# Phase C: the low-part subtractions for the 1x1 convolution inputs and the normalised features moved from GpSimd to VectorE

A Trainium2 kernel in raw Bass, reviewed for correctness before it was run.

## The reference

~~~python
import numpy as np
import jax
import jax.numpy as jnp
def _softmax(x, axis=-1):
    return jax.nn.softmax(x, axis=axis)
def _gelu(x):
    return jax.nn.gelu(x, approximate=True)
def _silu(x):
    return jax.nn.silu(x)
def _sigmoid(x):
    return jax.nn.sigmoid(x)
def _layernorm(x, axis=-1, eps=1e-05):
    m = jnp.mean(x, axis=axis, keepdims=True)
    v = jnp.var(x, axis=axis, keepdims=True)
    return (x - m) / jnp.sqrt(v + eps)
def _scatter_add(tgt, idx, src, axis=0):
    return tgt.at[idx].add(src)
def _segment_sum(src, seg, n):
    return jax.ops.segment_sum(src, seg, n)
kernel_name = 'mk_conv_preact_d2_conv_nchw512_r2_31fa46'
def setup_inputs(seed: int=0):
    np.random.seed(seed)
    _w = jnp.asarray
    def _rec_inputs():
        import jax
        import jax.numpy as jnp
        _gk = jax.random.key(seed)
        x = -0.0003929 + 0.9999 * jax.random.normal(jax.random.fold_in(_gk, 1), (8, 256, 32, 32), jnp.float32)
        return x
    x = _rec_inputs()
    def _L0_conv_setup():
        import jax, jax.numpy as jnp
        import numpy as np
        from jax import lax
        K = 5
        WIN = (1, 1, K, K)
        PAD = ((0, 0), (0, 0), (K // 2, K // 2), (K // 2, K // 2))
        T_POOL = 0.9
        def _conv(x, w, b, pad, dil=(1, 1), groups=1):
            y = lax.conv_general_dilated(x, w, (1, 1), pad, rhs_dilation=dil, dimension_numbers=('NCHW', 'OIHW', 'NCHW'), feature_group_count=groups)
            return y + b[None, :, None, None]
        def _cbs(x, w, b):
            return jax.nn.silu(_conv(x, w, b, ((0, 0), (0, 0))))
        def _maxpool(x):
            return lax.reduce_window(x, -jnp.inf, lax.max, WIN, (1, 1, 1, 1), PAD)
        def _sumpool(x):
            return lax.reduce_window(x, 0.0, lax.add, WIN, (1, 1, 1, 1), PAD)
        def _tmaxavg(x):
            return T_POOL * _maxpool(x) + (1.0 - T_POOL) * (_sumpool(x) / (K * K))
        def _rwpool(x):
            c = lax.stop_gradient(jnp.max(x))
            e = jnp.exp(x - c)
            return _sumpool(e * x) / (_sumpool(e) + 1e-06)
        key = jax.random.key(seed)
        ks = jax.random.split(key, 16)
        B, C1, H, W = (8, 256, 32, 32)
        c_ = C1 // 2
        c4 = c_ * 4
        C2 = 256
        f32 = jnp.float32
        def w(k, shape):
            return jax.random.normal(k, shape, f32) * 0.02
        return {'x': jax.random.normal(ks[0], (B, C1, H, W), f32), 'w_sta': w(ks[1], (c_, C1, 1, 1)), 'b_sta': jnp.zeros((c_,), f32), 'w_cv1': w(ks[2], (C2, c4, 1, 1)), 'b_cv1': jnp.zeros((C2,), f32), 'w_cv2': w(ks[3], (C2, c4, 1, 1)), 'b_cv2': jnp.zeros((C2,), f32), 'w_cvend': w(ks[4], (C2, c4, 1, 1)), 'b_cvend': jnp.zeros((C2,), f32), 'w_dwh': w(ks[5], (c4, 1, 1, 3)), 'b_dwh': jnp.zeros((c4,), f32), 'w_dwv': w(ks[6], (c4, 1, 3, 1)), 'b_dwv': jnp.zeros((c4,), f32), 'w_ddwh': w(ks[7], (c4, 1, 1, 3)), 'b_ddwh': jnp.zeros((c4,), f32), 'w_ddwv': w(ks[8], (c4, 1, 3, 1)), 'b_ddwv': jnp.zeros((c4,), f32), 'w_c1': w(ks[9], (c4, c4, 1, 1)), 'b_c1': jnp.zeros((c4,), f32)}
    _L0_conv_all = _L0_conv_setup()
    _L0_conv_in = {k: v for k, v in _L0_conv_all.items() if k in ('w_sta', 'b_sta', 'w_cv1', 'b_cv1', 'w_cv2', 'b_cv2', 'w_cvend', 'b_cvend', 'w_dwh', 'b_dwh', 'w_dwv', 'b_dwv', 'w_ddwh', 'b_ddwh', 'w_ddwv', 'b_ddwv', 'w_c1', 'b_c1')}
    del _L0_conv_all
    def _L1_conv_setup():
        import jax, jax.numpy as jnp
        import numpy as np
        DIM = 256
        key = jax.random.key(seed)
        k1, k2, k3 = jax.random.split(key, 3)
        x = jax.random.normal(k1, (4, DIM, 32, 32), dtype=jnp.float32)
        w1 = jax.random.normal(k2, (DIM, DIM), dtype=jnp.float32) * DIM ** (-0.5)
        w2 = jax.random.normal(k3, (DIM, DIM), dtype=jnp.float32) * DIM ** (-0.5)
        return {'x': x, 'w1': w1, 'w2': w2}
    _L1_conv_all = _L1_conv_setup()
    _L1_conv_in = {k: v for k, v in _L1_conv_all.items() if k in ('w1', 'w2')}
    del _L1_conv_all
    return {'x': x, 'L0_conv_w_sta': _L0_conv_in['w_sta'], 'L0_conv_b_sta': _L0_conv_in['b_sta'], 'L0_conv_w_cv1': _L0_conv_in['w_cv1'], 'L0_conv_b_cv1': _L0_conv_in['b_cv1'], 'L0_conv_w_cv2': _L0_conv_in['w_cv2'], 'L0_conv_b_cv2': _L0_conv_in['b_cv2'], 'L0_conv_w_cvend': _L0_conv_in['w_cvend'], 'L0_conv_b_cvend': _L0_conv_in['b_cvend'], 'L0_conv_w_dwh': _L0_conv_in['w_dwh'], 'L0_conv_b_dwh': _L0_conv_in['b_dwh'], 'L0_conv_w_dwv': _L0_conv_in['w_dwv'], 'L0_conv_b_dwv': _L0_conv_in['b_dwv'], 'L0_conv_w_ddwh': _L0_conv_in['w_ddwh'], 'L0_conv_b_ddwh': _L0_conv_in['b_ddwh'], 'L0_conv_w_ddwv': _L0_conv_in['w_ddwv'], 'L0_conv_b_ddwv': _L0_conv_in['b_ddwv'], 'L0_conv_w_c1': _L0_conv_in['w_c1'], 'L0_conv_b_c1': _L0_conv_in['b_c1'], 'L1_conv_w1': _L1_conv_in['w1'], 'L1_conv_w2': _L1_conv_in['w2']}
def reference(x, L0_conv_w_sta, L0_conv_b_sta, L0_conv_w_cv1, L0_conv_b_cv1, L0_conv_w_cv2, L0_conv_b_cv2, L0_conv_w_cvend, L0_conv_b_cvend, L0_conv_w_dwh, L0_conv_b_dwh, L0_conv_w_dwv, L0_conv_b_dwv, L0_conv_w_ddwh, L0_conv_b_ddwh, L0_conv_w_ddwv, L0_conv_b_ddwv, L0_conv_w_c1, L0_conv_b_c1, L1_conv_w1, L1_conv_w2):
    import jax
    import jax.numpy as jnp
    def _L0_conv_ref(x, w_sta, b_sta, w_cv1, b_cv1, w_cv2, b_cv2, w_cvend, b_cvend, w_dwh, b_dwh, w_dwv, b_dwv, w_ddwh, b_ddwh, w_ddwv, b_ddwv, w_c1, b_c1):
        import jax, jax.numpy as jnp
        import numpy as np
        from jax import lax
        K = 5
        WIN = (1, 1, K, K)
        PAD = ((0, 0), (0, 0), (K // 2, K // 2), (K // 2, K // 2))
        T_POOL = 0.9
        def _conv(x, w, b, pad, dil=(1, 1), groups=1):
            y = lax.conv_general_dilated(x, w, (1, 1), pad, rhs_dilation=dil, dimension_numbers=('NCHW', 'OIHW', 'NCHW'), feature_group_count=groups)
            return y + b[None, :, None, None]
        def _cbs(x, w, b):
            return jax.nn.silu(_conv(x, w, b, ((0, 0), (0, 0))))
        def _maxpool(x):
            return lax.reduce_window(x, -jnp.inf, lax.max, WIN, (1, 1, 1, 1), PAD)
        def _sumpool(x):
            return lax.reduce_window(x, 0.0, lax.add, WIN, (1, 1, 1, 1), PAD)
        def _tmaxavg(x):
            return T_POOL * _maxpool(x) + (1.0 - T_POOL) * (_sumpool(x) / (K * K))
        def _rwpool(x):
            c = lax.stop_gradient(jnp.max(x))
            e = jnp.exp(x - c)
            return _sumpool(e * x) / (_sumpool(e) + 1e-06)
        x_aux = _cbs(x, w_sta, b_sta)
        y1 = [x_aux]
        y2 = [x_aux]
        for _ in range(3):
            y1.append(_tmaxavg(y1[-1]))
            y2.append(_rwpool(y2[-1]))
        y = jnp.concatenate([_cbs(jnp.concatenate(y1, 1), w_cv1, b_cv1), _cbs(jnp.concatenate(y2, 1), w_cv2, b_cv2)], 1)
        C = y.shape[1]
        a = _conv(y, w_dwh, b_dwh, ((0, 0), (1, 1)), groups=C)
        a = _conv(a, w_dwv, b_dwv, ((1, 1), (0, 0)), groups=C)
        a = _conv(a, w_ddwh, b_ddwh, ((0, 0), (2, 2)), dil=(1, 2), groups=C)
        a = _conv(a, w_ddwv, b_ddwv, ((2, 2), (0, 0)), dil=(2, 1), groups=C)
        a = _conv(a, w_c1, b_c1, ((0, 0), (0, 0)))
        return _cbs(y * a, w_cvend, b_cvend)
    def _L1_conv_ref(x, w1, w2):
        import jax, jax.numpy as jnp
        import numpy as np
        DIM = 256
        b, c, h, w = x.shape
        scale = c ** (-0.5)
        f = x.reshape(b, c, h * w).transpose(0, 2, 1)
        q = jnp.einsum('bnc,dc->bnd', f, w1)
        attn = jnp.einsum('bnd,bmd->bnm', q, f) * scale
        attn = jax.nn.softmax(attn, axis=-1)
        v = jnp.einsum('bnc,dc->bnd', f, w2)
        mixed = jnp.einsum('bnm,bmd->bnd', attn, v)
        return mixed.transpose(0, 2, 1).reshape(b, c, h, w)
    def _gn(v, G=32, eps=1e-05):
        B_, C_, H_, W_ = v.shape
        g = v.reshape(B_, G, C_ // G, H_, W_)
        m = jnp.mean(g, axis=(2, 3, 4), keepdims=True)
        s = jnp.var(g, axis=(2, 3, 4), keepdims=True)
        return ((g - m) / jnp.sqrt(s + eps)).reshape(v.shape)
    def _ln_c(v, eps=1e-06):
        m = jnp.mean(v, axis=1, keepdims=True)
        s = jnp.var(v, axis=1, keepdims=True)
        return (v - m) / jnp.sqrt(s + eps)
    def _ln_t(v, eps=1e-05):
        m = jnp.mean(v, axis=-1, keepdims=True)
        s = jnp.var(v, axis=-1, keepdims=True)
        return (v - m) / jnp.sqrt(s + eps)
    def _to_tokens(v):
        B_, C_, H_, W_ = v.shape
        return v.reshape(B_, C_, H_ * W_).transpose(0, 2, 1)
    def _from_tokens(t, like):
        B_, C_, H_, W_ = like.shape
        return t.transpose(0, 2, 1).reshape(B_, C_, H_, W_)
    x = x + _L0_conv_ref(_gn(x), L0_conv_w_sta, L0_conv_b_sta, L0_conv_w_cv1, L0_conv_b_cv1, L0_conv_w_cv2, L0_conv_b_cv2, L0_conv_w_cvend, L0_conv_b_cvend, L0_conv_w_dwh, L0_conv_b_dwh, L0_conv_w_dwv, L0_conv_b_dwv, L0_conv_w_ddwh, L0_conv_b_ddwh, L0_conv_w_ddwv, L0_conv_b_ddwv, L0_conv_w_c1, L0_conv_b_c1)
    x = x + _L1_conv_ref(_gn(x), L1_conv_w1, L1_conv_w2)
    return x
_drawn_inputs = setup_inputs
def setup_inputs(seed=0):
    import zlib
    import numpy as np
    out = dict(_drawn_inputs(seed))
    spreads = {'L0_conv_b_sta': (0.0, 0.8),
     'L0_conv_b_cv1': (0.0, 0.8),
     'L0_conv_b_cv2': (0.0, 0.8),
     'L0_conv_b_cvend': (0.0, 2.0),
     'L0_conv_b_dwh': (0.0, 2.0),
     'L0_conv_b_dwv': (0.0, 0.8),
     'L0_conv_b_ddwh': (0.0, 0.8),
     'L0_conv_b_ddwv': (0.0, 0.8),
     'L0_conv_b_c1': (0.0, 0.8)}
    factors = {'L0_conv_w_sta': 8.0,
     'L0_conv_w_cv1': 8.0,
     'L0_conv_w_cv2': 8.0,
     'L0_conv_w_cvend': 8.0,
     'L0_conv_w_dwh': 8.0,
     'L0_conv_w_dwv': 8.0,
     'L0_conv_w_ddwh': 8.0,
     'L0_conv_w_ddwv': 8.0,
     'L0_conv_w_c1': 8.0,
     'L1_conv_w1': 30.069,
     'L1_conv_w2': 5.953}
    for name, (base, spread) in spreads.items():
        noise = np.random.default_rng([zlib.crc32(name.encode()), seed]).standard_normal(out[name].shape)
        drawn = base * np.exp(spread * noise) if base else spread * noise
        out[name] = jnp.asarray(drawn.astype(out[name].dtype))
    for name, factor in factors.items():
        out[name] = (out[name] * factor).astype(out[name].dtype)
    return out
~~~

## The kernel before

This version passed the check below.

Parts that the change does not touch are left out, as marked.

~~~python
import concourse.bass as bass
from concourse import mybir
from contextlib import ExitStack
F32 = mybir.dt.float32
F32R = mybir.dt.float32r
ALU = mybir.AluOpType
ACT = mybir.ActivationFunctionType
AX = mybir.AxisListType.X
RMAX = bass.bass_isa.ReduceOp.max
P = 128
B = 8
C = 256
CT = C // P
H = W = 32
N = H * W
HALF = 512
C4 = 512
KT = C4 // P
LEVELS = 3
WP = W + 4
GROUP = C // 32
T_POOL = 0.9
K2 = 25
LOWEST = -3.4028235e38
STAGES = 4
COLUMNS = {"b_sta": 1, "b_cv1": CT, "b_cv2": CT, "b_cvend": CT, "b_c1": KT,
           "taps": STAGES * KT * 3, "b_taps": STAGES * KT}
SPLIT = {"w1": (CT, C), "w2": (CT, C), "cvend": (KT, C), "c1": (KT, C4), "cv2": (KT, C)}
EXP_LN, SILU = "natural_log_exp_and_others", "silu_and_others"
# ... lines 30 to 42 left out
MIX = 8
# ... lines 44 to 47 left out
class Chain:
    def __init__(self, ctx, nc):
        def sb(name, shape):
            return ctx.enter_context(nc.sbuf_tensor(name, shape, F32))
        def counted(name, per):
            return Signal(ctx.enter_context(nc.semaphore("chain_" + name)), per)
# ... lines 54 to 67 left out
        self.borders = ctx.enter_context(nc.semaphore("chain_borders"))
        self.gate = ctx.enter_context(nc.semaphore("chain_gate"))
        self.n_borders = 2 + 2
    def borrow(self, ctx):
        def sb(name, shape):
            return ctx.enter_context(self.nc.sbuf_tensor(name, shape, F32))
# ... lines 74 to 79 left out
    def set_sum_borders(self):
        self.nc.gpsimd.memset(self.zero[:, :, :], 0.0).then_inc(self.borders, 1)
        self.nc.gpsimd.memset(self.tall_sum[:, :, :], 0.0).then_inc(self.borders, 1)
    def set_max_borders(self):
        self.nc.vector.memset(self.pairs[:, :, :], LOWEST).then_inc(self.borders, 1)
# ... lines 85 to 97 left out
    def turned_lo(self, dve, i, level, slot, hi, lo):
        wait(dve, self.hi_done, i, level + 1)
        self.nc.vector.tensor_tensor(lo, slot, hi.bitcast(F32), ALU.subtract).then_inc(self.lo_done.sem, 1)
    def box_sums_start(self, pool, i, level):
        wait(pool, self.zeroed, i, 1 + level)
        own = Steps(pool, self.summed, i, 6 * level)
        sa = self.sum_a[:, :].rearrange("p (h w) -> p h w", w=WP - 2)
# ... lines 105 to 107 left out
        self.add(own, self.sum_rows(), self.tall_sum[:, 0:H + 2], self.tall_sum[:, 1:H + 3])
    def box_sums_end(self, pool, i, level):
        own = Steps(pool, self.summed, i, 6 * level + 4)
        sv = self.sum_rows()
# ... lines 112 to 160 left out
class Pooled:
    ORDER = (0, 2, 1, 3)
    def __init__(self, ctx, nc, levels, chain):
        self.nc, self.chain = nc, chain
        self.second = ctx.enter_context(nc.sbuf_tensor("pooled", [P, N], F32))
        self.shared = ctx.enter_context(nc.sbuf_tensor("q_all", [P, KT, N], F32R))
        self.other = None
        self.second_in = Signal(ctx.enter_context(nc.semaphore("pooled_second_in")), 16)
        self.others_in = Signal(ctx.enter_context(nc.semaphore("pooled_others_in")), 16)
        self.stored = [ctx.enter_context(nc.semaphore(f"stored{u}")) for u in range(2)]
        self.hi_done = Signal(ctx.enter_context(nc.semaphore("pooled_hi")), KT)
        self.lo_done = Signal(ctx.enter_context(nc.semaphore("pooled_lo")), KT)
# ... lines 173 to 189 left out
    def split_lo(self, dve, i, n):
        k = self.ORDER[n]
        wait(dve, self.hi_done, i, n + 1)
        self.nc.vector.tensor_tensor(image2d(self.lo(k)), self.raw(k), image2d(self.hi(k)).bitcast(F32),
                                     ALU.subtract).then_inc(self.lo_done.sem, 1)
def phase_a(nc, x, w, consts, keep, levels, rmc, box, chain, pooled):
    with ExitStack() as ctx:
        def sb(name, shape, dt=F32):
            return ctx.enter_context(nc.sbuf_tensor(name, shape, dt))
        def sem(name):
            return ctx.enter_context(nc.semaphore(name))
# ... lines 201 to 216 left out
        ps = ctx.enter_context(nc.psum_tensor("ps_a", [P, 2, N], F32))
        ps_mean = ctx.enter_context(nc.psum_tensor("ps_mean", [P, HALF], F32))
        ps_var = ctx.enter_context(nc.psum_tensor("ps_var", [P, HALF], F32))
# ... lines 220 to 317 left out
        @block.gpsimd
        def _(pool):
            nc.gpsimd.memset(keep["minus_half"][:, :], -0.5).then_inc(rstd_done, 1)
            chain.set_sum_borders()
            pool.wait_ge(rstd_done, 1)
            def inverse_deviations(g):
                pool.wait_ge(eps_done, g + 1)
                nc.gpsimd.tensor_tensor(rstd[:, of_group(g)], spread[:, of_group(g)], keep["minus_half"][:, of_group(g)],
                                        ALU.pow).then_inc(rstd_done, 1)
            def low_parts(names):
                for k in names:
                    pool.wait_ge(split_done, list(SPLIT).index(k) + 1)
                    nc.gpsimd.tensor_tensor(keep[k + "_lo"][:, :, :], raw[k], keep[k + "_hi"][:, :, :].bitcast(F32),
                                            ALU.subtract).then_inc(low_done, 1)
            inverse_deviations(0)
            low_parts(("w1", "w2"))
            inverse_deviations(1)
            chain.box_sums_start(pool, 0, 0)
            low_parts(("cvend", "c1", "cv2"))
        @block.vector
        def _(dve):
# ... lines 339 to 343 left out
            def deviations(g):
# ... lines 345 to 350 left out
                dve.wait_ge(mv_done, (g + 1) * group * CT)
                nc.vector.tensor_tensor(dev[:, part], mv[:, part, 0], ps_mean[:, part], ALU.subtract).then_inc(dev_done, 1)
                dve.wait_ge(dev_done, 3 * g + 1)
                nc.vector.tensor_tensor(dev[:, part], dev[:, part], dev[:, part], ALU.mult).then_inc(dev_done, 1)
# ... lines 355 to 397 left out
def box_sum(nc, pe, box, out, hi, lo, lo_ready):
    rows, bank = P // W, HALF // W
    started = set()
    for part in (hi, lo):
        if part is lo:
            pe.wait_ge(*lo_ready)
        for k in range(N // P):
            first, end = max(rows * k - 2, 0), min(rows * k + rows + 2, H)
            for b in range(first // bank, (end - 1) // bank + 1):
                r0, r1 = max(first, b * bank), min(end, (b + 1) * bank)
                c0 = (r0 - (rows * k - 2)) * W
                last = nc.tensor.matmul(out[:, r0 * W:r1 * W], part[:, k * P:(k + 1) * P],
                                        box[:, c0:c0 + (r1 - r0) * W], start=(b not in started),
                                        stop=(part is lo and k == N // P - 1), skip_group_check=True)
                started.add(b)
    return last
def phase_b(nc, keep, levels, rmc, box, chain, pooled):
    with ExitStack() as ctx:
        def sb(name, shape, dt=F32):
            return ctx.enter_context(nc.sbuf_tensor(name, shape, dt))
        def sem(name):
            return ctx.enter_context(nc.semaphore("b_" + name))
# ... lines 420 to 433 left out
        ps_t = ctx.enter_context(nc.psum_tensor("ps_t", [P, 2, N], F32))
        ps_e = ctx.enter_context(nc.psum_tensor("ps_e", [P, N], F32))
        ps_ey = ctx.enter_context(nc.psum_tensor("ps_ey", [P, N], F32))
# ... lines 437 to 525 left out
        def _(act):
# ... lines 527 to 550 left out
            def step(level, q, h, u, m, behind, ahead, final):
# ... lines 552 to 554 left out
                if ahead:
                    product_hi(q + u, 1 - u)
                if m == B - 2 and not final:
                    chain.zero_next(act, level + 1)
            nc.scalar.preload_act_table_set(EXP_LN)
            act.wait_ge(eps_set, 1)
            images(act, head, step, lambda level, q, final: None)
        @block.gpsimd
        def _(pool):
            def e_low(q, u):
                pool.wait_ge(e_hi_done, q * 2 + u + 1)
                nc.gpsimd.tensor_tensor(e_lo[:, u], e[:, u], e_hi[:, u].bitcast(F32), ALU.subtract).then_inc(e_lo_done, 1)
            def product_low(q, u):
                pool.wait_ge(ey_hi_done, q * 2 + u + 1)
                nc.gpsimd.tensor_tensor(ey_lo[:, u], ey[:, u], ey_hi[:, u].bitcast(F32), ALU.subtract).then_inc(ey_lo_done, 1)
            def head(level, final):
                pool.wait_ge(tile_max_done, level + 1)
                pool.sem_inc(gate, 1)
                nc.gpsimd.partition_all_reduce(batch_max[:, :], tile_max[:, :], P, RMAX).then_inc(batch_max_done, 1)
                e_low(level * (B // 2), 0)
                e_low(level * (B // 2), 1)
                product_low(level * (B // 2), 0)
            def step(level, q, h, u, m, behind, ahead, final):
# ... lines 578 to 581 left out
                if m == 0:
                    chain.box_sums_end(pool, 0, level)
                if m == B - 2 and not final:
                    chain.box_sums_start(pool, 0, level + 1)
            pool.sem_inc(ey_lo_done, 2)
            nc.gpsimd.memset(eps[:, :], 1e-6).then_inc(eps_set, 1)
            images(pool, head, step, lambda level, q, final: None)
        @block.vector
        def _(dve):
# ... lines 591 to 600 left out
            def improve(q, u):
                n = q * 2 + u
                dve.wait_ge(newton_done, n * 2 + 3)
                nc.vector.scalar_tensor_tensor(newton[:, u], newton[:, u], 2.0, r[:, u], ALU.subtract, ALU.mult).then_inc(newton_done, 1)
            def divide(q, u):
                n = q * 2 + u
# ... lines 607 to 618 left out
            def step(level, q, h, u, m, behind, ahead, final):
# ... lines 620 to 625 left out
                if m == 0:
                    chain.column_maxima(dve, 0, level)
                if behind and not final:
                    maximum(q - 1 + u, h - 1 + u, 1 - u)
                if m == B - 3:
                    chain.mixture_of_sums(dve, level)
            def tail(level, q, final):
                divide(q - 1, 1)
                if not final:
                    maximum(q - 1, B // 2 - 1, 1)
            dve.sem_inc(ey_done, 2)
# ... lines 637 to 640 left out
def kept_tensors(ctx, nc):
    shapes = {"ident": [P, P], "group": [P, P], "cv1": [P, KT, C],
              "columns": [P, sum(COLUMNS.values())], "minus_half": [P, B * CT]}
    keep = {k: ctx.enter_context(nc.sbuf_tensor("k_" + k, v, F32)) for k, v in shapes.items()}
    at = 0
    for k, n in COLUMNS.items():
        keep[k] = keep["columns"][:, at:at + n]
        at += n
    keep["taps"] = keep["taps"].rearrange("p (s t k) -> p s t k", s=STAGES, t=KT)
    keep["b_taps"] = keep["b_taps"].rearrange("p (s t) -> p s t", s=STAGES)
    for k, (tiles, cols) in SPLIT.items():
        for part in ("_hi", "_lo"):
            keep[k + part] = ctx.enter_context(nc.sbuf_tensor("k_" + k + part, [P, tiles, cols], F32R))
# ... lines 654 to 670 left out
TILES = N // P
BEFORE = KT * STAGES - TILES
TURN_AT, BOX_AT = 1, TILES - 2
ORDER = (2, 3, 0, 1)
def phase_c(nc, x, out, keep, levels, box, chain, pooled):
    with ExitStack() as ctx:
        def sb(name, shape, dt=F32):
            return ctx.enter_context(nc.sbuf_tensor(name, shape, dt))
        def signal(name, per, credit=0):
            return Signal(ctx.enter_context(nc.semaphore("c_" + name)), per, credit)
# ... lines 681 to 687 left out
        pt_all = sb("pt_all", [P, KT, N], F32R)
        f_hi, f_lo = f_all[:, 0:CT], f_all[:, CT:KT]
        q_hi, q_lo = q_all[:, 0:CT], q_all[:, CT:KT]
        v_hi, v_lo = (v_all[:, k:k + CT].rearrange("p t (m c) -> p (t m) c", c=C) for k in (0, CT))
        pt_hi, pt_lo = pt_all[:, 0:2], pt_all[:, 2:4]
        a_hi, a_lo, y_hi, y_lo = f_all, q_all, v_all, pt_all
        prob = pooled.second
        mixed = sb("mixed", [P, 2, C])
# ... lines 696 to 707 left out
        slots = [ctx.enter_context(nc.psum_tensor(f"slot{n}", [P, N], F32)) for n in range(3)]
        ps_o = ctx.enter_context(nc.psum_tensor("ps_o", [P, HALF], F32))
        ps_ot = ctx.enter_context(nc.psum_tensor("ps_ot", [P, HALF], F32))
# ... lines 711 to 713 left out
        y_ready = signal("y_ready", KT)
        taps_centre = signal("taps_centre", KT * STAGES)
        taps = signal("taps", 2 * KT * STAGES)
        a_hi_done = signal("a_hi", KT)
        a_lo_done = signal("a_lo", KT)
        c1 = signal("c1", KT)
        gated = signal("gated", KT)
# ... lines 721 to 730 left out
        f_done = signal("f", CT)
        f_hi_done = signal("f_hi", CT)
        f_lo_done = signal("f_lo", CT)
        qv = signal("qv", 4)
        qv_hi = signal("qv_hi", 4)
# ... lines 736 to 747 left out
        stats_gate = ctx.enter_context(nc.semaphore("c_gate"))
# ... lines 749 to 757 left out
        def slot_uses(conv, attn, chained):
# ... lines 759 to 766 left out
            if conv:
                uses += [("c1", 0)] + ([("zt", 1)] if attn and chained else [])
                uses += [("c1", 1), ("c1", 2)] + ([] if attn or not chained else [("zt", 1)])
                if chained and attn:
                    uses += [("zb", 1), ("c1", 3)]
# ... lines 772 to 777 left out
        def slot_plan(conv, attn, chained):
            first = 1 if attn else 0
            return {use: slots[(first + n) % 3] for n, use in enumerate(slot_uses(conv, attn, chained))}
        def schedule(attn):
            if attn:
                return [(c + u, s) for c in range(0, KT, 2) for s in range(STAGES) for u in range(2)]
            return [(0, 0), (0, 1), (1, 0), (0, 2), (1, 1), (0, 3), (1, 2), (2, 0),
                    (1, 3), (2, 1), (3, 0), (2, 2), (3, 1), (2, 3), (3, 2), (3, 3)]
        def stage(n, attn):
            c, s = schedule(attn)[n]
            half = between[:, c % 2]
            c = ORDER[c]
            src, dst = ((y[:, c], half), (half, a[:, c]), (a[:, c], half), (half, a[:, c]))[s]
            return c, s, src, dst
        def finished(c, s, attn):
            return 2 * schedule(attn).index((c, s)) + 2
        def wait_before(eng, i, n, attn):
            c, s = schedule(attn)[n]
            if s:
                wait(eng, taps, i, finished(c, s - 1, attn))
            else:
                wait(eng, y_ready, i, c + 1)
                if c > 1:
                    wait(eng, taps, i, finished(c - 2, STAGES - 1, attn))
        @block.sync
        def _(sp):
            def load_chain(i):
                sp.dma_start(chain.wide[:, 0], levels[i]).then_inc(chain.loaded.sem, 16)
            def step(i, conv, attn, chained):
                if chained:
                    wait(sp, cv, i, 2 * CT)
                    load_chain(i + 1)
                    if attn:
                        wait(sp, turned, i - 1, TILES)
                    pooled.load_second(sp, i + 1)
                if attn:
                    wait(sp, result, i - 1, TILES)
                    sp.dma_start(out_v[i - 1], x1[:, :, :]).then_inc(stored.sem, 16)
                    wait(sp, stored, i - 1, 16)
                if conv:
                    sp.dma_start(x1[:, :, :], x_v[i]).then_inc(x_loaded.sem, 16)
                if chained:
                    wait(sp, c1, i, KT)
                    pooled.load_others(sp, i + 1)
            for u in range(2):
                sp.wait_ge(pooled.stored[u], 16 * (B // 2) * (LEVELS + 1))
            steps(sp, step)
        @block.gpsimd
        def _(pool):
            def inputs_lo(i, n):
                k = ORDER[n]
                wait(pool, a_hi_done, i, n + 1)
                nc.gpsimd.tensor_tensor(a_lo[:, k], a[:, k], a_hi[:, k].bitcast(F32), ALU.subtract).then_inc(a_lo_done.sem, 1)
            def step(i, conv, attn, chained):
                if attn:
                    wait(pool, norm, i - 1, 4)
                    nc.gpsimd.tensor_tensor(rstd[:, :], spread[:, :], keep["minus_half"][:, 0:CT], ALU.pow).then_inc(rstd_done.sem, 1)
                if attn and conv:
                    for t in range(CT):
                        wait(pool, f_hi_done, i - 1, t + 1)
                        nc.gpsimd.tensor_tensor(f_lo[:, t], a[:, t], f_hi[:, t].bitcast(F32), ALU.subtract).then_inc(f_lo_done.sem, 1)
                if conv:
                    for n in range(KT):
                        inputs_lo(i, n)
            steps(pool, step)
        @block.tensor
        def _(pe):
            def released(use, i, own):
                kind, k = use
                image = i if own else i - 1
                return {"cv": (y_ready, image, k + 1), "c1": (gated, image, k + 1), "ce": (ended, image, k + 1),
                        "qv": (qv_lo, i - 1, k + 1), "s": (prob_done, i - 1, k + 1), "t": (pt_lo_done, i - 1, k + 1),
                        "zt": (chain.lo_done, image, k + 1), "zb": (chain.done, image + 1, MIX * (k + 1))}[kind]
            def step(i, conv, attn, chained):
                uses, slots_of = slot_uses(conv, attn, chained), slot_plan(conv, attn, chained)
                before = slot_uses(True, True, conv)
                def claim(kind, k):
                    n = uses.index((kind, k))
                    if n >= 3:
                        wait(pe, *released(uses[n - 3], i, True))
                    elif attn:
                        wait(pe, *released(before[n - 3], i, False))
                    return slots_of[kind, k]
                def turn_level(level):
                    wait(pe, *((chain.done, i + 1, MIX * level) if level else (chain.loaded, i + 1, 16)))
                    slot = claim("zt", level)
                    for m in range(N // P):
                        last = nc.tensor.transpose(slot[:, cols(m)], chain.wide[:, level, cols(m)], keep["ident"][:, :])
                    last.then_inc(chain.turned.sem, 1)
                def box_level(level):
                    wait(pe, chain.hi_done, i, level + 1)
                    slot = claim("zb", level)
                    box_sum(nc, pe, box, slot, zt_hi, zt_lo,
                            (chain.lo_done.sem, chain.lo_done.at(i, level + 1))).then_inc(chain.boxed.sem, 1)
# ... lines 872 to 903 left out
                def cv2(m):
                    product_split("cv", m, "cv2", pooled.hi, pooled.lo, cv, pooled.ORDER, when(pooled.hi_done),
                                  when(pooled.lo_done))
                def c1_alone():
                    ms = range(KT - 1)
                    slot = [claim("c1", m) for m in ms]
                    for n, k in enumerate(ORDER):
                        for part, (name, inputs, done) in enumerate((("c1_hi", a_hi, a_hi_done), ("c1_lo", a_hi, a_hi_done),
                                                                     ("c1_hi", a_lo, a_lo_done))):
                            wait(pe, done, i, n + 1)
                            for m in ms:
# ... lines 915 to 928 left out
                def score(t):
                    wait(pe, qv_lo, i - 1, 2)
                    slot = claim("s", t)
                    for h in range(2):
                        hs = slice(h * HALF, (h + 1) * HALF)
                        last = split_product(slot[:, hs], [(q_hi[:, k, cols(t)], q_lo[:, k, cols(t)], f_hi[:, k, hs], f_lo[:, k, hs])
                                                           for k in range(CT)])
                    last.then_inc(scores.sem, 1)
# ... lines 937 to 975 left out
                if attn:
                    wait(pe, f_hi_done, i - 1, CT)
                    for m in range(CT):
                        slot = claim("qv", m)
                        for h in range(2):
                            hs = slice(h * HALF, (h + 1) * HALF)
                            last = split_product(slot[:, hs], [(keep["w1_hi"][:, k, cols(m)], keep["w1_lo"][:, k, cols(m)],
                                                                f_hi[:, k, hs], f_lo[:, k, hs]) for k in range(CT)],
                                                 lo_ready=lambda: wait(pe, f_lo_done, i - 1, CT))
                        last.then_inc(qv.sem, 1)
                    for half in range(2):
                        slot = claim("qv", 2 + half)
                        for m in range(4):
                            px = cols(4 * half + m)
                            last = split_product(slot[:, m * C:(m + 1) * C], [(f_hi[:, k, px], f_lo[:, k, px], keep["w2_hi"][:, k],
                                                                              keep["w2_lo"][:, k]) for k in range(CT)])
                        last.then_inc(qv.sem, 1)
# ... lines 993 to 1007 left out
                    turn_back(TILES - 2)
                    if not conv:
                        turn_back(TILES - 1)
                if conv:
                    if not attn:
                        if chained:
                            turn_level(0)
# ... lines 1015 to 1018 left out
                    for m in range(0 if attn else KT - 1, KT):
                        product_split("c1", m, "c1", tiles_of(a_hi), tiles_of(a_lo), c1, ORDER, when(a_hi_done), when(a_lo_done))
                        if attn and m == 0:
                            turn_back(TILES - 1)
# ... lines 1023 to 1035 left out
        def _(act):
            def step(i, conv, attn, chained):
                def silu_cv(k):
                    c = ORDER[k]
                    wait(act, cv, i, k + 1)
                    bias = keep["b_cv1"][:, c:c + 1] if c < CT else keep["b_cv2"][:, c - CT:c - CT + 1]
                    nc.scalar.activation(y[:, c], slots_of["cv", k][:, :], ACT.Silu, bias=bias).then_inc(y_ready.sem, 1)
                def centre_tap(n):
                    c, s, src, dst = stage(n, attn)
                    wait_before(act, i, n, attn)
                    if attn and schedule(attn)[n] == (2, 1):
                        wait(act, f_lo_done, i - 1, CT)
                    nc.scalar.activation(dst, src, ACT.Identity, scale=keep["taps"][:, s, c, 1:2],
                                         bias=keep["b_taps"][:, s, c:c + 1]).then_inc(taps_centre.sem, 1)
# ... lines 1050 to 1060 left out
                def inputs_hi(n):
                    wait(act, taps, i, finished(n, STAGES - 1, attn))
                    nc.scalar.copy(a_hi[:, ORDER[n]], a[:, ORDER[n]]).then_inc(a_hi_done.sem, 1)
                def gated_hi(m):
                    wait(act, gated, i, m + 1)
# ... lines 1066 to 1071 left out
                def level_hi(level):
                    chain.turned_hi(act, i, level, slots_of["zt", level][:, :], zt_hi[:, :])
                if conv and not attn:
                    for n, (c, s) in enumerate(schedule(attn)):
                        if s == 0:
                            silu_cv(c)
                        centre_tap(n)
                        if (c, s) == (KT - 1, 0):
                            level_hi(0)
                        if s == STAGES - 1 and c:
                            inputs_hi(c - 1)
                elif conv:
# ... lines 1084 to 1088 left out
                if attn:
                    for t in range(CT):
# ... lines 1091 to 1093 left out
                        wait(act, f_done, i - 1, t + 1)
                        nc.scalar.copy(f_hi[:, t], a[:, t]).then_inc(f_hi_done.sem, 1)
                if conv and attn:
                    for n in range(3, BEFORE - 2):
# ... lines 1098 to 1112 left out
                if attn:
                    if conv:
                        centre_tap(BEFORE)
                    for t in range(TILES):
# ... lines 1117 to 1125 left out
                        if t == TILES - 1:
                            turned_hi(t)
                        if conv and t and BEFORE + t + 1 < KT * STAGES:
                            centre_tap(BEFORE + t + 1)
                    if conv:
# ... lines 1131 to 1138 left out
                if conv:
# ... lines 1140 to 1142 left out
                    gated_hi(1)
                    if chained and not attn:
                        level_hi(1)
                    gated_hi(2)
# ... lines 1147 to 1165 left out
        def _(dve):
            def step(i, conv, attn, chained):
                def outer_taps(n):
                    c, s, src, dst = stage(n, attn)
                    wait(dve, taps_centre, i, n + 1)
                    src, dst = image2d(src), image2d(dst)
                    d = 1 if s < 2 else 2
                    for k, tap in ((0, 0), (1, 2)):
                        if tap == 0:
                            far, near = slice(d, W), slice(0, W - d)
                        else:
                            far, near = slice(0, W - d), slice(d, W)
                        o, u = (dst[:, :, far], src[:, :, near]) if s % 2 == 0 else (dst[:, far], src[:, near])
                        if k:
                            wait(dve, taps, i, 2 * n + 1)
                        nc.vector.scalar_tensor_tensor(o, u, keep["taps"][:, s, c, tap:tap + 1], o, ALU.mult, ALU.add).then_inc(taps.sem, 1)
                def turned_lo(t):
                    wait(dve, pt_hi_done, i - 1, t + 1)
                    nc.vector.tensor_tensor(pt_lo[:, t % 2], slots_of["t", t][:, :], pt_hi[:, t % 2].bitcast(F32),
                                            ALU.subtract).then_inc(pt_lo_done.sem, 1)
                def maximum(t):
                    wait(dve, scores, i - 1, t + 1)
                    nc.vector.tensor_reduce(minus_max[:, t:t + 1], slots_of["s", t][:, :], AX, ALU.max, negate=True).then_inc(maxed.sem, 1)
                def invert(t):
                    wait(dve, prob_done, i - 1, t + 1)
                    nc.vector.reciprocal(row_inv[:, t:t + 1], row_sum[:, t:t + 1]).then_inc(inverse.sem, 1)
                def add_attention(t):
                    wait(dve, back, i - 1, t + 1)
                    part = x1[:, :, t * P:(t + 1) * P]
                    nc.vector.tensor_tensor(part, ps_ot[:, 0:C].rearrange("p (d n) -> p d n", d=CT), part, ALU.add).then_inc(result.sem, 1)
                def gate(m):
                    wait(dve, c1, i, m + 1)
                    nc.vector.scalar_tensor_tensor(y[:, m], slots_of["c1", m][:, :], keep["b_c1"][:, m:m + 1], y[:, m],
                                                   ALU.add, ALU.mult).then_inc(gated.sem, 1)
                def gated_lo(m):
                    wait(dve, y_hi_done, i, m + 1)
                    nc.vector.tensor_tensor(y_lo[:, m], y[:, m], y_hi[:, m].bitcast(F32), ALU.subtract).then_inc(y_lo_done.sem, 1)
                def add_l0(m):
                    wait(dve, x_loaded, i, 16)
                    wait(dve, ended, i, m + 1)
                    nc.vector.tensor_tensor(x1[:, m], a[:, m], x1[:, m], ALU.add).then_inc(added.sem, 1)
                    wait(dve, added, i, m + 1)
                    for h in range(2):
                        nc.vector.bn_stats(stats[:, m, h, :], x1[:, m, h * HALF:(h + 1) * HALF]).then_inc(bn.sem, 1)
                def level_lo(level):
                    chain.turned_lo(dve, i, level, slots_of["zt", level][:, :], zt_hi[:, :], zt_lo[:, :])
                def level_mixture(level):
                    chain.mixture_of_boxes(dve, i, level, slots_of["zb", level][:, :])
                def level_maxima(level, *at):
                    chain.maxima(dve, i + 1, level, *at)
                slots_of = slot_plan(conv, attn, chained)
                before = iter(range(BEFORE if attn else KT * STAGES))
                if attn:
                    small = Steps(dve, norm, i - 1)
                    wait(dve, group_mean, i - 1, 1)
                    small.did(nc.vector.tensor_tensor(dev[:, :], mv[:, :, 0], ps_o[:, 0:CT], ALU.subtract))
                    small.wait()
                    small.did(nc.vector.tensor_tensor(dev[:, :], dev[:, :], dev[:, :], ALU.mult))
                    small.wait()
                    small.did(nc.vector.tensor_tensor(spread[:, :], dev[:, :], mv[:, :, 1], ALU.add))
                if conv:
                    outer_taps(next(before))
                if attn:
                    wait(dve, group_var, i - 1, 1)
                    small.did(nc.vector.tensor_scalar(spread[:, :], ps_ot[:, 0:CT], 1e-5, None, ALU.add))
                    small.did(nc.vector.tensor_scalar(gmean[:, :], ps_o[:, 0:CT], -1.0, None, ALU.mult))
                    small.wait()
                    wait(dve, rstd_done, i - 1, 1)
                    small.did(nc.vector.tensor_tensor(shift[:, :], gmean[:, :], rstd[:, :], ALU.mult))
                if conv:
                    outer_taps(next(before))
                if not conv:
                    for t in range(CT):
                        wait(dve, f_hi_done, i - 1, t + 1)
                        nc.vector.tensor_tensor(f_lo[:, t], a[:, t], f_hi[:, t].bitcast(F32), ALU.subtract).then_inc(f_lo_done.sem, 1)
                if conv:
                    for n in before:
                        outer_taps(n)
                        if chained and not attn and schedule(attn)[n] == (KT - 1, 0):
                            level_lo(0)
                        if attn and n == BEFORE - 3:
                            break
                if attn:
                    for k in range(4):
                        if conv and k == 2:
                            outer_taps(next(before))
                        wait(dve, qv_hi, i - 1, k + 1)
                        src = slots_of["qv", k][:, :]
                        if k < 2:
                            nc.vector.scalar_tensor_tensor(q_lo[:, k], src, C ** -0.5, q_hi[:, k].bitcast(F32),
                                                           ALU.mult, ALU.subtract).then_inc(qv_lo.sem, 1)
                        else:
                            nc.vector.tensor_tensor(v_all[:, CT + k - 2], src, v_all[:, k - 2].bitcast(F32),
                                                    ALU.subtract).then_inc(qv_lo.sem, 1)
                    maximum(0)
                    if conv:
                        outer_taps(BEFORE - 1)
                    for t in range(TILES):
                        if t:
                            turned_lo(t - 1)
                        if conv and t == 1:
                            outer_taps(BEFORE)
                        if conv and t:
                            outer_taps(BEFORE + t)
                        if t + 1 < TILES:
                            maximum(t + 1)
                        if chained and t == TURN_AT + 1:
                            level_lo(0)
                        if chained and 0 < t < TILES - 1:
                            level_maxima(0, *([0, 1] if t == 1 else [t]))
                        invert(t)
                        if t > 1:
                            add_attention(t - 2)
                    turned_lo(TILES - 1)
                if attn:
                    add_attention(TILES - 2)
                if chained:
                    if not attn:
                        level_maxima(0)
                    level_mixture(0)
                    level_maxima(1, 0, 1, 2)
                if conv:
                    gate(0)
                if attn:
                    add_attention(TILES - 1)
                if chained and attn:
                    level_lo(1)
                if chained:
                    level_maxima(1, 3, 4)
                if conv:
                    gate(1)
                    gated_lo(0)
                if chained:
                    if not attn:
                        level_lo(1)
                    level_maxima(1, 5)
                if conv:
                    gate(2)
                    gated_lo(1)
                if chained and attn:
                    level_maxima(1, 6)
                    level_mixture(1)
                if conv:
                    gate(3)
                    gated_lo(2)
                    gated_lo(3)
                if chained:
                    if not attn:
                        level_maxima(1, 6)
                        level_mixture(1)
# ... lines 1316 to 1318 left out
                    level_maxima(2, 3, 4)
                    level_lo(2)
                    pooled.split_lo(dve, i + 1, 2)
                    pooled.split_lo(dve, i + 1, 3)
# ... lines 1323 to 1336 left out
def program(nc, x, w, consts, levels, out):
    with ExitStack() as ctx:
# ... lines 1339 to 1341 left out
        box = ctx.enter_context(nc.sbuf_tensor("box", [P, 8 * W], F32R))
        with ExitStack() as stem_and_levels:
            chain.borrow(stem_and_levels)
            rmc = stem_and_levels.enter_context(nc.sbuf_tensor("rmc", [P, B], F32))
# ... lines 1346 to 1348 left out
def kernel(**inputs):
# ... lines 1350 to 1360 left out
    aps = {k: nc.dram_tensor("in_" + k, v.shape, F32, kind="ExternalInput").ap() for k, v in arrays.items()}
    levels = nc.dram_tensor("levels", ((LEVELS + 1) * B, P, N), F32, kind="Internal").ap()
    out = nc.dram_tensor("out", (B, C, H, W), F32, kind="ExternalOutput").ap()
# ... lines 1364 to 1370 left out
~~~

## The change

Phase C splits its fp32 matmul operands into high and low float32r parts. The low parts `a_lo` (inputs of the c1 convolution) and `f_lo` (normalised features of the attention block) were subtracted on GpSimd, which is slower at two-input elementwise work and shares SBUF ports with VectorE. The change issues both on VectorE through `inputs_lo` and `normalised_lo`, placed between the depthwise taps in the first image and around the attention tiles in later ones. GpSimd keeps only the `pow` for the reciprocal deviation.

~~~diff
--- before.py
+++ after.py
@@ -823,23 +823,12 @@
                 sp.wait_ge(pooled.stored[u], 16 * (B // 2) * (LEVELS + 1))
             steps(sp, step)
         @block.gpsimd
         def _(pool):
-            def inputs_lo(i, n):
-                k = ORDER[n]
-                wait(pool, a_hi_done, i, n + 1)
-                nc.gpsimd.tensor_tensor(a_lo[:, k], a[:, k], a_hi[:, k].bitcast(F32), ALU.subtract).then_inc(a_lo_done.sem, 1)
             def step(i, conv, attn, chained):
                 if attn:
                     wait(pool, norm, i - 1, 4)
                     nc.gpsimd.tensor_tensor(rstd[:, :], spread[:, :], keep["minus_half"][:, 0:CT], ALU.pow).then_inc(rstd_done.sem, 1)
-                if attn and conv:
-                    for t in range(CT):
-                        wait(pool, f_hi_done, i - 1, t + 1)
-                        nc.gpsimd.tensor_tensor(f_lo[:, t], a[:, t], f_hi[:, t].bitcast(F32), ALU.subtract).then_inc(f_lo_done.sem, 1)
-                if conv:
-                    for n in range(KT):
-                        inputs_lo(i, n)
             steps(pool, step)
         @block.tensor
         def _(pe):
             def released(use, i, own):
@@ -1192,8 +1181,15 @@
                 def add_attention(t):
                     wait(dve, back, i - 1, t + 1)
                     part = x1[:, :, t * P:(t + 1) * P]
                     nc.vector.tensor_tensor(part, ps_ot[:, 0:C].rearrange("p (d n) -> p d n", d=CT), part, ALU.add).then_inc(result.sem, 1)
+                def inputs_lo(n):
+                    k = ORDER[n]
+                    wait(dve, a_hi_done, i, n + 1)
+                    nc.vector.tensor_tensor(a_lo[:, k], a[:, k], a_hi[:, k].bitcast(F32), ALU.subtract).then_inc(a_lo_done.sem, 1)
+                def normalised_lo(t):
+                    wait(dve, f_hi_done, i - 1, t + 1)
+                    nc.vector.tensor_tensor(f_lo[:, t], a[:, t], f_hi[:, t].bitcast(F32), ALU.subtract).then_inc(f_lo_done.sem, 1)
                 def gate(m):
                     wait(dve, c1, i, m + 1)
                     nc.vector.scalar_tensor_tensor(y[:, m], slots_of["c1", m][:, :], keep["b_c1"][:, m:m + 1], y[:, m],
                                                    ALU.add, ALU.mult).then_inc(gated.sem, 1)
@@ -1233,17 +1229,22 @@
                     wait(dve, rstd_done, i - 1, 1)
                     small.did(nc.vector.tensor_tensor(shift[:, :], gmean[:, :], rstd[:, :], ALU.mult))
                 if conv:
                     outer_taps(next(before))
-                if not conv:
+                if attn:
                     for t in range(CT):
-                        wait(dve, f_hi_done, i - 1, t + 1)
-                        nc.vector.tensor_tensor(f_lo[:, t], a[:, t], f_hi[:, t].bitcast(F32), ALU.subtract).then_inc(f_lo_done.sem, 1)
+                        normalised_lo(t)
+                        if conv:
+                            outer_taps(next(before))
                 if conv:
                     for n in before:
                         outer_taps(n)
-                        if chained and not attn and schedule(attn)[n] == (KT - 1, 0):
-                            level_lo(0)
+                        if not attn:
+                            c, s = schedule(attn)[n]
+                            if chained and (c, s) == (KT - 1, 0):
+                                level_lo(0)
+                            if s == STAGES - 1:
+                                inputs_lo(c)
                         if attn and n == BEFORE - 3:
                             break
                 if attn:
                     for k in range(4):
@@ -1276,8 +1277,11 @@
                         invert(t)
                         if t > 1:
                             add_attention(t - 2)
                     turned_lo(TILES - 1)
+                    if conv:
+                        for n in range(KT):
+                            inputs_lo(n)
                 if attn:
                     add_attention(TILES - 2)
                 if chained:
                     if not attn:
~~~

## The check

The check is the build for the chip, then a run in the instruction-level simulator with its race detector on. The run must end, and the outputs must be finite and agree with the reference within bounds. The ways it can end:

A. it passes
B. a data race: two accesses to the same memory (SBUF, PSUM or DRAM) that nothing orders, a PSUM bank conflict among them
C. a semaphore race: a wait that different increments can meet, or an increment or clear that is not ordered with a wait and can change what the wait sees
D. deadlock or hang: instructions wait on each other for ever, whether the build finds the cycle, the simulator stops, or the run times out
E. NaN or inf turns up in an output or on the way
F. wrong values: finite, but they differ from the reference by more than the check allows
G. a read of memory that was never written or still holds another tile's data, or an access out of bounds
H. the build refuses the kernel: no space, an operand or instruction that the hardware rules do not allow, or a check of the builder such as low-precision accumulation
I. the chip stops the program with an error

## The review, before the run

The arithmetic, operands and semaphore increments are unchanged. What changes is the in-order stream that holds the waits. VectorE also produces `taps`, which ScalarE needs before it can produce `a_hi`, so the order of waits is the main risk.

**Steady trips (attn and conv), taps.** `before` is `iter(range(8))`.
- Taps 0 and 1 run as before. The new loop takes `normalised_lo(0)`, tap 2, `normalised_lo(1)`, tap 3.
- `for n in before` then takes 4 and 5 and breaks at `BEFORE - 3`. Tap 6 falls at `k == 2`, tap 7 follows `maximum(0)`, and 8 to 15 run in the tile loop. None is lost or repeated.
- ScalarE copies both `f_hi` tiles before its `range(3, BEFORE - 2)` loop. Centre tap 3 needs tap 1, and centre tap 4 needs tap 2, which stands behind only `f_hi(0)`. No cycle is visible.

**`f_lo` (`f_all[:, 2:4]`).** Its earlier readers are c1 of the previous image through `a_hi`, and cv2 of the current image through `pooled.hi` and `pooled.lo`. VectorE passed `wait(dve, c1, i, m + 1)` for m = 3 in the previous step, and in this one `wait(dve, group_mean, i - 1, 1)`, which TensorE raises after both cv2 calls. The overwrite of `a[:, 0]` is still held by `wait(act, f_lo_done, i - 1, CT)`. Safe.

**`a_lo` (`q_all`), steady trips.** VectorE passed `maximum(7)`, so every score matmul has finished reading `q_all`. `a_hi_done` follows ScalarE's wait on the final taps, so VectorE reading its own `a` is ordered by a semaphore chain. Safe.

**Counts.** `a_lo_done` still gets four increments per image and `f_lo_done` two. Each has a single producing engine, and the last trip (attn, no conv) still does `f_lo` on VectorE.

**First image (conv, not attn).** This is the place that deserves the least trust. The schedule is 0:(0,0), 1:(0,1), 2:(1,0), 3:(0,2), 4:(1,1), 5:(0,3), 6:(1,2), 7:(2,0), 8:(1,3), and so on.

VectorE now runs `if s == STAGES - 1: inputs_lo(c)` straight after the tap.
- After `outer_taps(5)`, which is (0,3), it reaches `inputs_lo(0)`.
- There it stops at `wait(dve, a_hi_done, i, n + 1)`, a wait for 1.
- By then it has incremented `taps` 6 × 2 = 12 times.

ScalarE supplies `a_hi` one column later: `if s == STAGES - 1 and c: inputs_hi(c - 1)`.
- At n = 5, c is 0, so nothing is copied.
- n = 6 needs `finished(1, 1)` = 10, which is met.
- n = 7 needs `finished(0, 3)` = 12, which is met, plus `y_ready`, which does not depend on this VectorE wait.
- n = 8 is (1,3). `wait_before` demands `finished(1, 2)` = 2·6 + 2 = 14, the second increment of `outer_taps(6)`.
- `inputs_hi(0)` comes only after that centre tap.

So VectorE holds `outer_taps(6)` behind `a_hi_done >= 1`, and ScalarE holds `inputs_hi(0)` behind `taps >= 14`. `a_hi_done` is `signal("a_hi", KT)` with credit 0, and `inputs_hi` is its only visible producer. Nothing breaks the cycle.

In the old kernel GpSimd took this wait, so VectorE ran on to tap 6. The ScalarE lag was harmless there. The new call could have followed the same one-column lag.

**Build rules and numerics.** VectorE already writes float32r low parts in the same form, as in `gated_lo` and the final-trip `f_lo`. Both inputs are full 128-partition SBUF tensors, and nothing is newly allocated. Values would be the same if the program ended.

Phases A and B are unchanged, so the first failure should be the stall on image 0 of phase C.

A 2%, B 2%, C 1%, D 93%, E 0%, F 1%, G 0%, H 1%, I 0%.

Forecast: D

## The result

The version deadlocked.

~~~text
DeadlockException: Deadlock detected!
simulate(): machine quiescent with 22 timeline(s) still parked — deadlock:
  core 0 I-2455: parked on SemWait { wait: SyncWait { sync_type: semaphore, id: 171, ant_name: Some("c_c1"), wait_mode: sem_ge_imm, wait_value: Some(4), wait_reg: None }, receive_overhead_ns: 0 }
  core 0 I-2532: parked on SemWait { wait: SyncWait { sync_type: semaphore, id: 181, ant_name: Some("c_norm"), wait_mode: sem_ge_reg, wait_value: None, wait_reg: Some("Pool_tmp_2529") }, receive_overhead_ns: 35 }
  core 0 I-2533: parked on DeviceAcquire { device: Engine { engine: Pool, component: WAIT_STAGE }, role: OTHER, parts: DeviceParts { mask: 65535, mode: 0 } }
  core 0 I-2634: parked on SemWait { wait: SyncWait { sync_type: semaphore, id: 105, ant_name: Some("chain_hi"), wait_mode: sem_ge_imm, wait_value: Some(1), wait_reg: None }, receive_overhead_ns: 12 }
  core 0 I-5213: parked on SemWait { wait: SyncWait { sync_type: semaphore, id: 168, ant_name: Some("c_taps"), wait_mode: sem_ge_imm, wait_value: Some(14), wait_reg: None }, receive_overhead_ns: 8 }
  core 0 I-5215: parked on DeviceAcquire { device: Engine { engine: Activation, component: WAIT_STAGE }, role: OTHER, parts: DeviceParts { mask: 65535, mode: 0 } }
  core 0 I-5217: parked on DeviceAcquire { device: Engine { engine: Activation, component: WAIT_STAGE }, role: OTHER, parts: DeviceParts { mask: 65535, mode: 0 } }
  core 0 I-5219: parked on DeviceAcquire { device: Engine { engine: Activation, component: WAIT_STAGE }, role: OTHER, parts: DeviceParts { mask: 65535, mode: 0 } }
  core 0 I-5221: parked on DeviceAcquire { device: Engine { engine: Activation, component: WAIT_STAGE }, role: OTHER, parts: DeviceParts { mask: 65535, mode: 0 } }
  core 0 I-5812: parked on SemWait { wait: SyncWait { sync_type: semaphore, id: 169, ant_name: Some("c_a_hi"), wait_mode: sem_ge_imm, wait_value: Some(1), wait_reg: None }, receive_overhead_ns: 7 }
  core 0 I-5814: parked on DeviceAcquire { device: Engine { engine: DVE, component: WAIT_STAGE }, role: OTHER, parts: DeviceParts { mask: 65535, mode: 0 } }
  core 0 I-5816: parked on DeviceAcquire { device: Engine { engine: DVE, component: WAIT_STAGE }, role: OTHER, parts: DeviceParts { mask: 65535, mode: 0 } }
  core 0 I-5818: parked on DeviceAcquire { device: Engine { engine: DVE, component: WAIT_STAGE }, role: OTHER, parts: DeviceParts { mask: 65535, mode: 0 } }
  core 0 I-5820: parked on DeviceAcquire { device: Engine { engine: DVE, component: WAIT_STAGE }, role: OTHER, parts: DeviceParts { mask: 65535, mode: 0 } }
[cut]
~~~

## The repair

A later version passed the same check. Against the failing version:

~~~diff
--- before.py
+++ after.py
@@ -1236,22 +1236,24 @@
                         if conv:
                             outer_taps(next(before))
                 if conv:
                     for n in before:
                         outer_taps(n)
                         if not attn:
                             c, s = schedule(attn)[n]
                             if chained and (c, s) == (KT - 1, 0):
                                 level_lo(0)
-                            if s == STAGES - 1:
-                                inputs_lo(c)
+                            if s == STAGES - 1 and c:
+                                inputs_lo(c - 1)
                         if attn and n == BEFORE - 3:
                             break
+                    if not attn:
+                        inputs_lo(KT - 1)
                 if attn:
                     for k in range(4):
                         if conv and k == 2:
                             outer_taps(next(before))
                         wait(dve, qv_hi, i - 1, k + 1)
                         src = slots_of["qv", k][:, :]
                         if k < 2:
                             nc.vector.scalar_tensor_tensor(q_lo[:, k], src, C ** -0.5, q_hi[:, k].bitcast(F32),
                                                            ALU.mult, ALU.subtract).then_inc(qv_lo.sem, 1)
~~~

## Why

The fault is the placement of `inputs_lo(c)` in VectorE's tap loop for the first image (conv, not attn). It sits directly after the last tap of column c:

`if s == STAGES - 1:`
`    inputs_lo(c)`

Its wait, `wait(dve, a_hi_done, i, n + 1)`, depends on ScalarE. ScalarE makes the high part one column later: `if s == STAGES - 1 and c: inputs_hi(c - 1)`.

**Code order on the two engines.** The first-image schedule has (0,3) at n = 5, (1,2) at n = 6, (2,0) at n = 7 and (1,3) at n = 8.
- VectorE: `outer_taps(5)`, then `inputs_lo(0)`, then `outer_taps(6)`.
- ScalarE: `centre_tap(6)`, `centre_tap(7)`, `centre_tap(8)`, and only then `inputs_hi(0)`.

**The cycle.**
- Each `outer_taps` adds two to `taps`, so VectorE reaches `inputs_lo(0)` with `taps` at 12. It waits there for `a_hi_done` to reach 1.
- ScalarE's n = 6 needs `finished(1, 1)` = 10, and n = 7 needs `finished(0, 3)` = 12. Both are met.
- Its n = 8 needs `finished(1, 2)` = 2·6 + 2 = 14. The two missing increments belong to `outer_taps(6)`, which stands behind VectorE's wait.
- The increment VectorE wants comes from `inputs_hi(0)`, which stands behind ScalarE's wait.

The tool shows these two values: `c_taps` with `wait_value: Some(14)` and `c_a_hi` with `wait_value: Some(1)`. One image makes 32 `taps` increments, so 14 belongs to image 0.

**The other rows follow from this.**
- `c_c1` at 4 fits the sync engine's `wait(sp, c1, i, KT)`.
- `c_norm` fits GpSimd's `wait(pool, norm, i - 1, 4)`; GpSimd has nothing left to do in the first image.
- `chain_hi` at 1 fits TensorE's `box_level(0)`. ScalarE's `level_hi(0)` comes only after n = 10.

Before the change GpSimd took the `a_hi_done` wait, so VectorE ran on to tap 6 and ScalarE's lag did no harm.

**The repair.** `if s == STAGES - 1 and c: inputs_lo(c - 1)` gives VectorE the same lag.
- `inputs_lo(0)` now follows `outer_taps(8)`. By then `centre_tap(8)` has run, since `outer_taps(8)` waits for it. `inputs_hi(0)` follows and needs only `taps` ≥ 12.
- The added `if not attn: inputs_lo(KT - 1)` supplies the last column, which the lagged loop no longer reaches. It keeps `a_lo_done` at four increments per image.

Both edits are needed, and together they cure the cycle; no wait was removed or weakened.

The failing placement on VectorE would also have closed a cycle at column 1, where `inputs_lo(1)` follows tap 8 and `inputs_hi(1)` follows centre tap 13, which needs `taps` 24. Column 2 closes likewise: `inputs_lo(2)` follows tap 13, and `inputs_hi(2)` follows centre tap 15, which needs 30. This is counted from the code, not run, because the program stopped at column 0.

The repair leaves `normalised_lo` and the steady-trip `inputs_lo` calls after `turned_lo(TILES - 1)` as they were. They had no part in the fault, and the later version passed with them.

Not settled: the tool's list is cut after 14 of 22 parked timelines, and the call that makes `a_hi` for the last column of the first image is among the left-out lines. That call does not bear on the cycle found.

## On a chip

It would hang a chip too: two engines wait on semaphores that only later instructions in each other's in-order streams raise. This rests on the code's order and on the Trainium skill's pages "TensorE: Matmul & The Clock Gate", which calls the ScalarE and VectorE queues strict FIFO, and "Debugging Trainium Hangs", which lists unsatisfiable semaphore waits as a cause of hangs. No chip run is shown.

## The review in hindsight

The review was right. The step that decided it was laying the first-image schedule out by index and comparing `inputs_lo(c)` on VectorE with `inputs_hi(c - 1)` on ScalarE at the same tap. The numbers it derived, `taps >= 14` against `a_hi_done >= 1`, are the values the tool's message shows for `c_taps` and `c_a_hi`. It also named the remedy, "the same one-column lag", which is the repair's first edit.

It stopped at column 0. Counting on would have shown that columns 1 and 2 close cycles as well, so moving the column 0 call alone would not have been enough.

## What to carry to other kernels

When a waiting instruction moves from an idle engine to a busy one, everything after it on the new engine is held by that wait. List what the new engine still has to signal, and check that the producer needs none of it before it makes the awaited increment.

When two engines walk one schedule, compare the offset at which each takes the same item. A consumer placed earlier than the producer's lag closes a cycle if any step the producer takes before it makes the item needs a step the consumer takes after its wait.

Do the count separately for each trip shape: here the first image used a different schedule from the later ones, and only its placement was repaired.
